# Reordering the one-hot lookup prologue: three-slot split-table buffers and a new ACT and DVE schedule for the hot tables

A Trainium2 kernel in raw Bass, reviewed for correctness before it was run.

## The reference

~~~python
import numpy as np
import jax
import jax.numpy as jnp
def _softmax(x, axis=-1):
    return jax.nn.softmax(x, axis=axis)
def _gelu(x):
    return jax.nn.gelu(x, approximate=True)
def _silu(x):
    return jax.nn.silu(x)
def _sigmoid(x):
    return jax.nn.sigmoid(x)
def _layernorm(x, axis=-1, eps=1e-05):
    m = jnp.mean(x, axis=axis, keepdims=True)
    v = jnp.var(x, axis=axis, keepdims=True)
    return (x - m) / jnp.sqrt(v + eps)
def _scatter_add(tgt, idx, src, axis=0):
    return tgt.at[idx].add(src)
def _segment_sum(src, seg, n):
    return jax.ops.segment_sum(src, seg, n)
kernel_name = 'mk_dlrm_tower_d1_rec_r8_90fccf'
def setup_inputs(seed: int=0):
    np.random.seed(seed)
    _w = jnp.asarray
    def _rec_inputs():
        import jax
        import jax.numpy as jnp
        _tk = jax.random.key(seed)
        ids = jnp.stack([jax.random.randint(jax.random.fold_in(_tk, 200 + f), (512,), 0, v, jnp.int32) for f, v in enumerate([1250, 1000, 1250, 1250, 12500, 1250, 125000, 1000, 12500, 1250, 1250, 1250, 12500, 1000, 12500, 12500, 1000, 12500, 1250, 1000, 1250, 1000, 12500, 1000, 1250, 1000])], axis=1)
        tbl_0 = 0.05 * jax.random.normal(jax.random.fold_in(_tk, 500 + 0), (1250, 128), jnp.float32)
        tbl_1 = 0.05 * jax.random.normal(jax.random.fold_in(_tk, 500 + 1), (1000, 128), jnp.float32)
        tbl_2 = 0.05 * jax.random.normal(jax.random.fold_in(_tk, 500 + 2), (1250, 128), jnp.float32)
        tbl_3 = 0.05 * jax.random.normal(jax.random.fold_in(_tk, 500 + 3), (1250, 128), jnp.float32)
        tbl_4 = 0.05 * jax.random.normal(jax.random.fold_in(_tk, 500 + 4), (12500, 128), jnp.float32)
        tbl_5 = 0.05 * jax.random.normal(jax.random.fold_in(_tk, 500 + 5), (1250, 128), jnp.float32)
        tbl_6 = 0.05 * jax.random.normal(jax.random.fold_in(_tk, 500 + 6), (125000, 128), jnp.float32)
        tbl_7 = 0.05 * jax.random.normal(jax.random.fold_in(_tk, 500 + 7), (1000, 128), jnp.float32)
        tbl_8 = 0.05 * jax.random.normal(jax.random.fold_in(_tk, 500 + 8), (12500, 128), jnp.float32)
        tbl_9 = 0.05 * jax.random.normal(jax.random.fold_in(_tk, 500 + 9), (1250, 128), jnp.float32)
        tbl_10 = 0.05 * jax.random.normal(jax.random.fold_in(_tk, 500 + 10), (1250, 128), jnp.float32)
        tbl_11 = 0.05 * jax.random.normal(jax.random.fold_in(_tk, 500 + 11), (1250, 128), jnp.float32)
        tbl_12 = 0.05 * jax.random.normal(jax.random.fold_in(_tk, 500 + 12), (12500, 128), jnp.float32)
        tbl_13 = 0.05 * jax.random.normal(jax.random.fold_in(_tk, 500 + 13), (1000, 128), jnp.float32)
        tbl_14 = 0.05 * jax.random.normal(jax.random.fold_in(_tk, 500 + 14), (12500, 128), jnp.float32)
        tbl_15 = 0.05 * jax.random.normal(jax.random.fold_in(_tk, 500 + 15), (12500, 128), jnp.float32)
        tbl_16 = 0.05 * jax.random.normal(jax.random.fold_in(_tk, 500 + 16), (1000, 128), jnp.float32)
        tbl_17 = 0.05 * jax.random.normal(jax.random.fold_in(_tk, 500 + 17), (12500, 128), jnp.float32)
        tbl_18 = 0.05 * jax.random.normal(jax.random.fold_in(_tk, 500 + 18), (1250, 128), jnp.float32)
        tbl_19 = 0.05 * jax.random.normal(jax.random.fold_in(_tk, 500 + 19), (1000, 128), jnp.float32)
        tbl_20 = 0.05 * jax.random.normal(jax.random.fold_in(_tk, 500 + 20), (1250, 128), jnp.float32)
        tbl_21 = 0.05 * jax.random.normal(jax.random.fold_in(_tk, 500 + 21), (1000, 128), jnp.float32)
        tbl_22 = 0.05 * jax.random.normal(jax.random.fold_in(_tk, 500 + 22), (12500, 128), jnp.float32)
        tbl_23 = 0.05 * jax.random.normal(jax.random.fold_in(_tk, 500 + 23), (1000, 128), jnp.float32)
        tbl_24 = 0.05 * jax.random.normal(jax.random.fold_in(_tk, 500 + 24), (1250, 128), jnp.float32)
        tbl_25 = 0.05 * jax.random.normal(jax.random.fold_in(_tk, 500 + 25), (1000, 128), jnp.float32)
        _rk = jax.random.fold_in(_tk, 7)
        r_dense_features = -0.000520686 + 1.00062 * jax.random.normal(jax.random.fold_in(_rk, 101), (512, 128), jnp.float32)
        W_top1 = 0.0405887 * jax.random.normal(jax.random.fold_in(_tk, 801), (607, 512), jnp.float32)
        W_top2 = 0.0441942 * jax.random.normal(jax.random.fold_in(_tk, 802), (512, 256), jnp.float32)
        W_top3 = 0.0625 * jax.random.normal(jax.random.fold_in(_tk, 803), (256, 1), jnp.float32)
        b_top1 = jnp.zeros((512,), jnp.float32)
        b_top2 = jnp.zeros((256,), jnp.float32)
        return (r_dense_features, ids, tbl_0, tbl_1, tbl_2, tbl_3, tbl_4, tbl_5, tbl_6, tbl_7, tbl_8, tbl_9, tbl_10, tbl_11, tbl_12, tbl_13, tbl_14, tbl_15, tbl_16, tbl_17, tbl_18, tbl_19, tbl_20, tbl_21, tbl_22, tbl_23, tbl_24, tbl_25, W_top1, b_top1, W_top2, b_top2, W_top3)
    r_dense_features, ids, tbl_0, tbl_1, tbl_2, tbl_3, tbl_4, tbl_5, tbl_6, tbl_7, tbl_8, tbl_9, tbl_10, tbl_11, tbl_12, tbl_13, tbl_14, tbl_15, tbl_16, tbl_17, tbl_18, tbl_19, tbl_20, tbl_21, tbl_22, tbl_23, tbl_24, tbl_25, W_top1, b_top1, W_top2, b_top2, W_top3 = _rec_inputs()
    def _L0_rec_setup():
        import jax, jax.numpy as jnp
        import numpy as np
        NUM_SPARSE = 26
        EMBED_DIM = 128
        BATCH = 2048
        key = jax.random.key(seed)
        k1, k2 = jax.random.split(key)
        dense_features = jax.random.normal(k1, (BATCH, EMBED_DIM), dtype=jnp.float32)
        sparse_features = jax.random.normal(k2, (BATCH, NUM_SPARSE, EMBED_DIM), dtype=jnp.float32)
        return {'dense_features': dense_features, 'sparse_features': sparse_features}
    _L0_rec_all = _L0_rec_setup()
    _L0_rec_in = {k: v for k, v in _L0_rec_all.items() if k in ()}
    del _L0_rec_all
    return {'r_dense_features': r_dense_features, 'ids': ids, 'tbl_0': tbl_0, 'tbl_1': tbl_1, 'tbl_2': tbl_2, 'tbl_3': tbl_3, 'tbl_4': tbl_4, 'tbl_5': tbl_5, 'tbl_6': tbl_6, 'tbl_7': tbl_7, 'tbl_8': tbl_8, 'tbl_9': tbl_9, 'tbl_10': tbl_10, 'tbl_11': tbl_11, 'tbl_12': tbl_12, 'tbl_13': tbl_13, 'tbl_14': tbl_14, 'tbl_15': tbl_15, 'tbl_16': tbl_16, 'tbl_17': tbl_17, 'tbl_18': tbl_18, 'tbl_19': tbl_19, 'tbl_20': tbl_20, 'tbl_21': tbl_21, 'tbl_22': tbl_22, 'tbl_23': tbl_23, 'tbl_24': tbl_24, 'tbl_25': tbl_25, 'W_top1': W_top1, 'b_top1': b_top1, 'W_top2': W_top2, 'b_top2': b_top2, 'W_top3': W_top3}
def reference(r_dense_features, ids, tbl_0, tbl_1, tbl_2, tbl_3, tbl_4, tbl_5, tbl_6, tbl_7, tbl_8, tbl_9, tbl_10, tbl_11, tbl_12, tbl_13, tbl_14, tbl_15, tbl_16, tbl_17, tbl_18, tbl_19, tbl_20, tbl_21, tbl_22, tbl_23, tbl_24, tbl_25, W_top1, b_top1, W_top2, b_top2, W_top3):
    import jax
    import jax.numpy as jnp
    def _L0_rec_ref(dense_features, sparse_features):
        import jax, jax.numpy as jnp
        import numpy as np
        NUM_SPARSE = 26
        EMBED_DIM = 128
        BATCH = 2048
        F = NUM_SPARSE + 1
        combined = jnp.concatenate([dense_features[:, None, :], sparse_features], axis=1)
        interactions = jnp.einsum('bfd,bgd->bfg', combined, combined)
        iu, ju = jnp.triu_indices(F, k=1)
        interactions_flat = interactions[:, iu, ju]
        return jnp.concatenate([dense_features, interactions_flat], axis=1)
    e = jnp.stack([tbl_0[ids[:, 0]], tbl_1[ids[:, 1]], tbl_2[ids[:, 2]], tbl_3[ids[:, 3]], tbl_4[ids[:, 4]], tbl_5[ids[:, 5]], tbl_6[ids[:, 6]], tbl_7[ids[:, 7]], tbl_8[ids[:, 8]], tbl_9[ids[:, 9]], tbl_10[ids[:, 10]], tbl_11[ids[:, 11]], tbl_12[ids[:, 12]], tbl_13[ids[:, 13]], tbl_14[ids[:, 14]], tbl_15[ids[:, 15]], tbl_16[ids[:, 16]], tbl_17[ids[:, 17]], tbl_18[ids[:, 18]], tbl_19[ids[:, 19]], tbl_20[ids[:, 20]], tbl_21[ids[:, 21]], tbl_22[ids[:, 22]], tbl_23[ids[:, 23]], tbl_24[ids[:, 24]], tbl_25[ids[:, 25]]], axis=1)
    z = _L0_rec_ref(r_dense_features, e)
    z = z.reshape(z.shape[0], -1)
    h = jnp.concatenate([z, r_dense_features], axis=1)
    h = jnp.maximum(h @ W_top1 + b_top1, 0.0)
    h = jnp.maximum(h @ W_top2 + b_top2, 0.0)
    y = h @ W_top3
    return y
_drawn_inputs = setup_inputs
def setup_inputs(seed=0):
    import zlib
    import numpy as np
    out = dict(_drawn_inputs(seed))
    spreads = {'b_top1': (0.0, 0.1), 'b_top2': (0.0, 0.1)}
    factors = {}
    for name, (base, spread) in spreads.items():
        noise = np.random.default_rng([zlib.crc32(name.encode()), seed]).standard_normal(out[name].shape)
        drawn = base * np.exp(spread * noise) if base else spread * noise
        out[name] = jnp.asarray(drawn.astype(out[name].dtype))
    for name, factor in factors.items():
        out[name] = (out[name] * factor).astype(out[name].dtype)
    return out
~~~

## The kernel before

This version passed the check below.

~~~python
from contextlib import ExitStack
import numpy as np
import concourse.bass as bass
from concourse import mybir
F32 = mybir.dt.float32
F32R = mybir.dt.float32r
I32 = mybir.dt.int32
ALU = mybir.AluOpType
ACT = mybir.ActivationFunctionType
TABLES = 26
FEATURES = TABLES + 1
SLOTS = 32
COLUMNS = 14
PAIR_PARTS = 4
HOT = (1, 7, 13, 16, 19, 21)
GATHERED = tuple(i for i in range(TABLES) if i not in HOT)
GATHERS = len(GATHERED) // 2
GROUPS = tuple(range(min(4, GATHERS - n)) for n in range(0, GATHERS, 4))
EARLY = (2, 4)
FEATURE_OF = (0, *(1 + i for i in HOT), *(1 + i for i in GATHERED))
def pair_places():
    for k in range(4):
        for g in range(SLOTS):
            for i in range(PAIR_PARTS):
                c = 4 * i + k
                if g >= FEATURES or c >= COLUMNS:
                    yield 32 * k + g, i, None, False
                elif c + 1 <= g <= c + 13:
                    yield 32 * k + g, i, (c, g), False
                elif c + 14 < FEATURES and g != c + 14:
                    yield 32 * k + g, i, (min(g, c + 14), max(g, c + 14)), True
                else:
                    yield 32 * k + g, i, None, False
def dlrm_program(nc, ids, table_starts, gathered_tables, hot_ids, hot_tables, dense, w_dense, w_pairs, w2, columns,
                 late_rows, y):
    batch, dim = dense.shape
    P = 128
    tiles, units, unit = batch // P, 2, 64
    hidden1, hidden2 = w_pairs.shape[2], w2.shape[1]
    n1, n2 = hidden1 // P, hidden2 // P
    quads = 8
    halves = unit // 4 // quads
    n_hot = len(HOT)
    hot_rows = [next(r for r in range(P, 0, -1) if table.shape[0] % r == 0) for table in hot_tables]
    hot_parts = [table.shape[0] // r for table, r in zip(hot_tables, hot_rows)]
    max_parts = max(hot_parts)
    n_groups = len(GROUPS)
    ring = 6
    hot_list = [(n, c) for n in range(n_hot) for c in range(hot_parts[n])]
    act_share = [i for i, (n, c) in enumerate(hot_list) if c % 4 == 3]
    assert halves == 2 and n_groups == 3 and hidden1 == 512 and 1 + n_hot + 2 * GATHERS == FEATURES
    with ExitStack() as ctx:
        def sbuf(name, shape, dt=F32):
            return ctx.enter_context(nc.sbuf_tensor(name, shape, dt))
        def psum(name, shape):
            return ctx.enter_context(nc.psum_tensor(name, shape, F32))
        def sem(name):
            return ctx.enter_context(nc.semaphore(name))
        ids_sb = sbuf("ids_sb", [P, tiles * units, GATHERS], I32)
        starts_sb = sbuf("starts_sb", [P, GATHERS], I32)
        row_at = sbuf("row_at", [P, tiles * units, GATHERS], I32)
        rows = sbuf("rows", [P, tiles * units, GATHERS, dim])
        dense_rows = sbuf("dense_rows", [P, tiles, dim])
        whole_t = sbuf("whole_t", [P, 1 + n_hot, batch])
        features_t = sbuf("features_t", [P, P, SLOTS])
        pairs = sbuf("pairs", [P, PAIR_PARTS, P])
        late_sb = sbuf("late_sb", [P, PAIR_PARTS], I32)
        w_pairs_sb = sbuf("w_pairs_sb", [P, PAIR_PARTS, hidden1])
        w_dense_sb = sbuf("w_dense_sb", [P, 2, hidden1])
        w_dense_sum = sbuf("w_dense_sum", [P, hidden1])
        w2_sb = sbuf("w2_sb", [P, n1, hidden2])
        columns_sb = sbuf("columns_sb", [P, n1 + n2 + n2])
        b1_sb, b2_sb, w3_sb = columns_sb[:, 0:n1], columns_sb[:, n1:n1 + n2], columns_sb[:, n1 + n2:n1 + 2 * n2]
        hidden1_t = sbuf("hidden1_t", [P, n1, P])
        hidden2_t = sbuf("hidden2_t", [P, n2, P])
        y_row = sbuf("y_row", [1, batch])
        ident = sbuf("ident", [P, P])
        row_ids = sbuf("row_ids", [P, n_hot, max_parts])
        hot_ids_sb = sbuf("hot_ids_sb", [P, n_hot, batch], I32)
        table_sb = sbuf("table_sb", [P, n_hot, max_parts * dim])
        table_hi = sbuf("table_hi", [P, 2, max_parts * dim], F32R)
        table_lo = sbuf("table_lo", [P, 2, max_parts * dim], F32R)
        distance = sbuf("distance", [P, batch])
        one_hot = sbuf("one_hot", [P, ring, batch], F32R)
        turn_ps = psum("turn_ps", [P, 3, 512])
        gram_ps = psum("gram_ps", [P, 2, quads, P])
        dense_ps = psum("dense_ps", [P, 512])
        ids_in, dense_in, rows_found = sem("ids_in"), sem("dense_in"), sem("rows_found")
        hot_in = [sem(f"hot_in{n}") for n in range(n_hot)]
        weights_in = sem("weights_in")
        w_dense_summed, start_zeroed = sem("w_dense_summed"), sem("start_zeroed")
        ident_zeroed, ident_made, row_ids_made = sem("ident_zeroed"), sem("ident_made"), sem("row_ids_made")
        hi_made, lo_made, distance_made = sem("hi_made"), sem("lo_made"), sem("distance_made")
        one_hot_dve, one_hot_act = sem("one_hot_dve"), sem("one_hot_act")
        one_hot_used, whole_made, dense_turned = sem("one_hot_used"), sem("whole_made"), sem("dense_turned")
        rows_in = [[sem(f"rows_in{at}_{n}") for n in range(n_groups)] for at in range(tiles * units)]
        turned = [[sem(f"turned{u}{n}") for n in range(n_groups)] for u in range(units)]
        placed_act, placed_dve, whole_placed = sem("placed_act"), sem("placed_dve"), sem("whole_placed")
        gram_done, pairs_plain, pairs_whole = sem("gram_done"), sem("pairs_plain"), sem("pairs_whole")
        layer1_done, layer1_out = sem("layer1_done"), sem("layer1_out")
        layer2_done, layer2_out = sem("layer2_done"), sem("layer2_out")
        layer3_done, y_out, y_stored = sem("layer3_done"), sem("y_out"), sem("y_stored")
        n_weight_loads = 5
        act_groups, dve_groups = range(0, n_groups, 2), range(1, n_groups, 2)
        slots = features_t[:, :, :].rearrange("p b s -> p s b")
        def wait_placed(engine, t, u, n):
            if n in act_groups:
                engine.wait_ge(placed_act, (t * units + u) * len(act_groups) + n // 2 + 1)
            else:
                engine.wait_ge(placed_dve, (t * units + u) * len(dve_groups) + n // 2 + 1)
        def place(copy, u, n):
            slot = 1 + n_hot + 8 * n
            count = 2 * len(GROUPS[n])
            src = turn_ps[:, n, 0:count * unit].rearrange("p (s b) -> p s b", b=unit)
            return copy(slots[:, slot:slot + count, u * unit:(u + 1) * unit], src)
        def pair_block(u, half, j, k, first, count):
            at = FEATURES * j + first + k
            src = gram_ps[32 * j:32 * j + 32, half, :, at:at + 4 * (count - 1) + 1:4].rearrange("p q i -> p i q")
            b = u * unit + half * quads * 4 + j
            return pairs[32 * k:32 * k + 32, 0:count, b:b + 4 * (quads - 1) + 1:4], src
        def hot_bank(n):
            return gram_ps[:, n % 2, 0:4, :].rearrange("p q c -> p (q c)")
        layer1_at = [dense_ps[:, m * P:(m + 1) * P] for m in range(n1)]
        layer2_at = [dense_ps[:, m * P:(m + 1) * P] for m in range(n2)]
        layer3_at = dense_ps[0:1, n2 * P:(n2 + 1) * P]
        last_layer1_at = [layer1_at[0], layer1_at[1], turn_ps[:, 0, 0:P], turn_ps[:, 0, P:2 * P]]
        last_layer2_at = [turn_ps[:, 1 + m, 0:P] for m in range(n2)]
        last_layer3_at = gram_ps[0:1, 0, 0, :]
        y_line = y.rearrange("(o b) c -> o (b c)", o=1)
        with nc.Block() as block:
            @block.sync
            def _(sp):
                sp.dma_start(ids_sb[:, :, :], ids).then_inc(ids_in, 16)
                sp.dma_start(starts_sb[:, :], table_starts).then_inc(ids_in, 16)
                for n, table in enumerate(hot_tables):
                    sp.dma_start(hot_ids_sb[:, n, :], hot_ids[n:n + 1, :].broadcast_to([P, batch])).then_inc(hot_in[n], 16)
                    if n > 0:
                        sp.dma_start(table_sb[0:hot_rows[n], n, 0:hot_parts[n] * dim],
                                     table.rearrange("(p c) d -> p (c d)", c=hot_parts[n])).then_inc(hot_in[n], 16)
                sp.dma_start(late_sb[:, :], late_rows).then_inc(weights_in, 16)
                sp.dma_start(w_dense_sb[:, :, :], w_dense.rearrange("c p n -> p c n")).then_inc(weights_in, 16)
                sp.dma_start(w_pairs_sb[:, :, :], w_pairs).then_inc(weights_in, 16)
                sp.dma_start(w2_sb[:, :, :], w2.rearrange("(c p) n -> p c n", p=P)).then_inc(weights_in, 16)
                with sp.Fori(0, tiles) as t:
                    sp.wait_ge(y_out, t + 1)
                    sp.dma_start(y_line[:, bass.ds(t * P, P)], y_row[0:1, bass.ds(t * P, P)]).then_inc(y_stored, 16)
                sp.wait_ge(y_stored, 16 * tiles)
            @block.gpsimd
            def _(pool):
                nc.gpsimd.memset(ident[:, :], 0.0).then_inc(ident_zeroed, 1)
                for n in range(n_hot):
                    nc.gpsimd.iota(row_ids[:, n, 0:hot_parts[n]], pattern=[[1, hot_parts[n]]], base=0,
                                   channel_multiplier=hot_parts[n], allow_small_or_imprecise_dtypes=True).then_inc(row_ids_made, 1)
                pool.wait_ge(ident_zeroed, 1)
                nc.gpsimd.affine_select(out=ident[:, :], in_=ident[:, :], compare_op=ALU.not_equal, fill=1.0,
                                        base=0, pattern=[[-1, P]], channel_multiplier=1).then_inc(ident_made, 1)
                pool.wait_ge(rows_found, 1)
                for t in range(tiles):
                    for u in range(units):
                        for n, group in enumerate(GROUPS):
                            for m in group:
                                at = t * units + u
                                pool.indirect_dma_start(rows[:, at, 4 * n + m, :], None, gathered_tables,
                                                        bass.IndirectOffsetOnAxis(ap=row_at[:, at, 4 * n + m:4 * n + m + 1], axis=0)
                                                        ).then_inc(rows_in[at][n], 16)
            @block.scalar
            def _(act):
                act.dma_start(table_sb[0:hot_rows[0], 0, 0:hot_parts[0] * dim],
                              hot_tables[0].rearrange("(p c) d -> p (c d)", c=hot_parts[0])).then_inc(hot_in[0], 16)
                act.dma_start(dense_rows[:, :, :], dense.rearrange("(t p) d -> p t d", p=P)).then_inc(dense_in, 16)
                act.dma_start(columns_sb[:, :], columns).then_inc(weights_in, 16)
                def place_groups(t, u):
                    if t >= 1:
                        act.wait_ge(gram_done, ((t - 1) * units + u + 1) * halves)
                    for n in act_groups:
                        act.wait_ge(turned[u][n], t + 1)
                        place(act.copy, u, n).then_inc(placed_act, 1)
                def one_hot_part(i):
                    n, c = hot_list[i]
                    r = hot_rows[n]
                    if i >= ring:
                        act.wait_ge(one_hot_used, i - ring + 1)
                    if act_share.index(i) >= 1:
                        act.wait_ge(one_hot_act, act_share.index(i))
                    nc.scalar.activation(distance[0:r, :], hot_ids_sb[0:r, n, :], ACT.Abs, scale=-1.0,
                                         bias=row_ids[0:r, n, c:c + 1]).then_inc(distance_made, 1)
                    act.wait_ge(distance_made, act_share.index(i) + 1)
                    nc.scalar.activation(one_hot[0:r, i % ring, :], distance[0:r, :], ACT.Relu, scale=-1.0,
                                         bias=1.0).then_inc(one_hot_act, 1)
                act.wait_ge(row_ids_made, n_hot)
                for n in range(n_hot):
                    act.wait_ge(hot_in[n], 32)
                    if n >= 2:
                        act.wait_ge(one_hot_used, sum(hot_parts[:n - 1]))
                    r, c = hot_rows[n], hot_parts[n] * dim
                    nc.scalar.activation(table_hi[0:r, n % 2, 0:c], table_sb[0:r, n, 0:c], ACT.Copy).then_inc(hi_made, 1)
                    if n == 0:
                        act.wait_ge(dense_turned, 1)
                        nc.scalar.activation(whole_t[:, 0, :], turn_ps[:, 0, :], ACT.Copy).then_inc(whole_made, 1)
                    if n >= 2:
                        nc.scalar.activation(whole_t[:, n - 1, :], hot_bank(n - 2), ACT.Copy).then_inc(whole_made, 1)
                    if n - 1 in EARLY:
                        act.wait_ge(start_zeroed, 2)
                        place_groups(0, EARLY.index(n - 1))
                    for i in act_share:
                        if hot_list[i][0] == n:
                            one_hot_part(i)
                for n in range(n_hot - 2, n_hot):
                    act.wait_ge(one_hot_used, sum(hot_parts[:n + 1]))
                    nc.scalar.activation(whole_t[:, n + 1, :], hot_bank(n), ACT.Copy).then_inc(whole_made, 1)
                act.wait_ge(weights_in, 16 * n_weight_loads)
                def plain_pairs(t, u):
                    for half in range(halves):
                        act.wait_ge(gram_done, (t * units + u) * halves + half + 1)
                        for j in range(4):
                            for k in range(4):
                                last = act.copy(*pair_block(u, half, j, k, 0, len(range(k, COLUMNS, 4))))
                            last.then_inc(pairs_plain, 1)
                def layer1_relu(t, at, one_bank):
                    for m in range(n1):
                        if one_bank and m == 0:
                            act.wait_ge(layer1_done, 2 * t + 2)
                        if not one_bank and m % 2 == 0:
                            act.wait_ge(layer1_done, 2 * t + m // 2 + 1)
                        nc.scalar.activation(hidden1_t[:, m, :], at[m], ACT.Relu, bias=b1_sb[:, m:m + 1]).then_inc(layer1_out, 1)
                def layer2_relu(t, at):
                    act.wait_ge(layer2_done, t + 1)
                    for m in range(n2):
                        nc.scalar.activation(hidden2_t[:, m, :], at[m], ACT.Relu, bias=b2_sb[:, m:m + 1]).then_inc(layer2_out, 1)
                def results(t, at, own):
                    act.wait_ge(layer3_done, t + 1)
                    nc.scalar.activation(y_row[0:1, own], at, ACT.Copy).then_inc(y_out, 1)
                for t in range(tiles):
                    last = t == tiles - 1
                    plain_pairs(t, 0)
                    if t >= 1:
                        if last:
                            layer2_relu(t - 1, layer2_at)
                        place_groups(t, 1)
                        if not last:
                            layer2_relu(t - 1, layer2_at)
                    plain_pairs(t, 1)
                    if not last:
                        place_groups(t + 1, 0)
                    if t >= 1:
                        results(t - 1, layer3_at, slice((t - 1) * P, t * P))
                    layer1_relu(t, last_layer1_at if last else layer1_at, one_bank=not last)
                layer2_relu(tiles - 1, last_layer2_at)
                results(tiles - 1, last_layer3_at, slice(batch - P, batch))
            @block.vector
            def _(dve):
                nc.vector.memset(features_t[:, :, FEATURES:SLOTS], 0.0).then_inc(start_zeroed, 1)
                nc.vector.memset(pairs[:, PAIR_PARTS - 1, :], 0.0).then_inc(start_zeroed, 1)
                dve.wait_ge(ids_in, 32)
                starts = starts_sb[:, :].rearrange("p (o g) -> p o g", o=1).broadcast_to([P, tiles * units, GATHERS])
                nc.vector.tensor_tensor(row_at[:, :, :], ids_sb[:, :, :], starts, ALU.add).then_inc(rows_found, 1)
                dve.wait_ge(row_ids_made, n_hot)
                def place_whole(t, u):
                    b = t * P + u * unit
                    nc.vector.tensor_copy(slots[:, 0:1 + n_hot, u * unit:(u + 1) * unit],
                                          whole_t[:, :, b:b + unit]).then_inc(whole_placed, 1)
                def place_groups(t, u):
                    if t >= 1:
                        dve.wait_ge(gram_done, ((t - 1) * units + u + 1) * halves)
                        place_whole(t, u)
                    for n in dve_groups:
                        dve.wait_ge(turned[u][n], t + 1)
                        place(nc.vector.tensor_copy, u, n).then_inc(placed_dve, 1)
                def low_part(n):
                    r, c = hot_rows[n], hot_parts[n] * dim
                    dve.wait_ge(hi_made, n + 1)
                    nc.vector.tensor_tensor(table_lo[0:r, n % 2, 0:c], table_sb[0:r, n, 0:c],
                                            table_hi[0:r, n % 2, 0:c].bitcast(F32), ALU.subtract).then_inc(lo_made, 1)
                low_part(0)
                for i, (n, c) in enumerate(hot_list):
                    r = hot_rows[n]
                    if c == 0:
                        dve.wait_ge(hot_in[n], 32)
                    if i not in act_share:
                        if i >= ring:
                            dve.wait_ge(one_hot_used, i - ring + 1)
                        nc.vector.tensor_scalar(one_hot[0:r, i % ring, :], hot_ids_sb[0:r, n, :], row_ids[0:r, n, c:c + 1],
                                                None, ALU.is_equal).then_inc(one_hot_dve, 1)
                    if c == hot_parts[n] // 2 + 1 and n + 1 < n_hot:
                        low_part(n + 1)
                    if c == 2 and n - 1 in EARLY:
                        dve.wait_ge(start_zeroed, 2)
                        place_groups(0, EARLY.index(n - 1))
                dve.wait_ge(weights_in, 16 * n_weight_loads)
                nc.vector.tensor_tensor(w_dense_sum[:, :], w_dense_sb[:, 0, :], w_dense_sb[:, 1, :], ALU.add).then_inc(w_dense_summed, 1)
                dve.wait_ge(whole_made, 1 + n_hot)
                def late_pairs(t, u):
                    for half in range(halves):
                        for j in range(4):
                            dve.wait_ge(pairs_plain, ((t * units + u) * halves + half) * 4 + j + 1)
                            for k in range(4):
                                count = len(range(k, FEATURES - COLUMNS, 4))
                                dst, src = pair_block(u, half, j, k, COLUMNS, count)
                                late = late_sb[32 * k:32 * k + 32, 0:count].rearrange("p (i o) -> p i o", o=1)
                                last = nc.vector.copy_predicated(dst, late.broadcast_to([32, count, quads]), src)
                        last.then_inc(pairs_whole, 1)
                place_whole(0, 0)
                place_whole(0, 1)
                for t in range(tiles):
                    late_pairs(t, 0)
                    if t >= 1:
                        place_groups(t, 1)
                    late_pairs(t, 1)
                    if t + 1 < tiles:
                        place_groups(t + 1, 0)
            @block.tensor
            def _(pe):
                def transpose_groups(t, u):
                    for n, group in enumerate(GROUPS):
                        pe.wait_ge(rows_in[t * units + u][n], 16 * len(group))
                        for m in group:
                            last = nc.tensor.transpose(turn_ps[:, n, m * P:(m + 1) * P], rows[:, t * units + u, 4 * n + m, :], ident[:, :])
                        last.then_inc(turned[u][n], 1)
                def products(t, u, first=False):
                    pe.wait_ge(whole_placed, t * units + u + 1)
                    for n in range(n_groups):
                        wait_placed(pe, t, u, n)
                    for half in range(halves):
                        if not first:
                            pe.wait_ge(pairs_whole, (t * units + u - 1) * halves + half + 1)
                        for q in range(quads):
                            b = u * unit + (half * quads + q) * 4
                            last = nc.tensor.matmul(gram_ps[:, half, q, 0:4 * FEATURES], features_t[:, b:b + 4, :],
                                                    features_t[:, b:b + 4, 0:FEATURES], start=True, stop=True)
                        last.then_inc(gram_done, 1)
                def layer1(t, at):
                    pe.wait_ge(pairs_whole, (t + 1) * units * halves)
                    for m in range(n1):
                        nc.tensor.matmul(at[m], w_dense_sum[:, m * P:(m + 1) * P], whole_t[:, 0, t * P:(t + 1) * P], start=True, stop=False)
                        for i in range(PAIR_PARTS):
                            last = nc.tensor.matmul(at[m], w_pairs_sb[:, i, m * P:(m + 1) * P], pairs[:, i, :],
                                                    start=False, stop=(i == PAIR_PARTS - 1))
                        if m % 2 == 1:
                            last.then_inc(layer1_done, 1)
                def layer2(t):
                    pe.wait_ge(layer1_out, (t + 1) * n1)
                    for m in range(n2):
                        for i in range(n1):
                            last = nc.tensor.matmul(layer2_at[m], w2_sb[:, i, m * P:(m + 1) * P],
                                                    hidden1_t[:, i, :], start=(i == 0), stop=(i == n1 - 1))
                    last.then_inc(layer2_done, 1)
                def layer3(t, at):
                    pe.wait_ge(layer2_out, (t + 1) * n2)
                    for i in range(n2):
                        last = nc.tensor.matmul(at, w3_sb[:, i:i + 1], hidden2_t[:, i, :], start=(i == 0), stop=(i == n2 - 1))
                    last.then_inc(layer3_done, 1)
                pe.wait_ge(ident_made, 1)
                pe.wait_ge(dense_in, 16)
                for t in range(tiles):
                    last = nc.tensor.transpose(turn_ps[:, 0, t * P:(t + 1) * P], dense_rows[:, t, :], ident[:, :])
                last.then_inc(dense_turned, 1)
                for i, (n, c) in enumerate(hot_list):
                    r = hot_rows[n]
                    if c == 0:
                        pe.wait_ge(lo_made, n + 1)
                        if n >= 2:
                            pe.wait_ge(whole_made, n)
                    if i in act_share:
                        pe.wait_ge(one_hot_act, act_share.index(i) + 1)
                    else:
                        pe.wait_ge(one_hot_dve, i + 1 - len([a for a in act_share if a < i]))
                    nc.tensor.matmul(hot_bank(n), table_hi[0:r, n % 2, c * dim:(c + 1) * dim],
                                     one_hot[0:r, i % ring, :], start=(c == 0), stop=False)
                    nc.tensor.matmul(hot_bank(n), table_lo[0:r, n % 2, c * dim:(c + 1) * dim],
                                     one_hot[0:r, i % ring, :], start=False, stop=(c == hot_parts[n] - 1)).then_inc(one_hot_used, 1)
                    if c == hot_parts[n] - 1 and n in EARLY:
                        u = EARLY.index(n)
                        pe.wait_ge(whole_made, 1)
                        if u == 1:
                            for g in range(n_groups):
                                wait_placed(pe, 0, 0, g)
                        transpose_groups(0, u)
                pe.wait_ge(whole_made, 1 + n_hot)
                pe.wait_ge(w_dense_summed, 1)
                for t in range(tiles):
                    last = t == tiles - 1
                    products(t, 0, first=(t == 0))
                    if t >= 1:
                        if last:
                            layer2(t - 1)
                        transpose_groups(t, 1)
                        if not last:
                            layer2(t - 1)
                    products(t, 1)
                    if not last:
                        transpose_groups(t + 1, 0)
                    if t >= 1:
                        layer3(t - 1, layer3_at)
                        pe.wait_ge(y_out, t)
                    layer1(t, last_layer1_at if last else layer1_at)
                for i in range(n1):
                    pe.wait_ge(layer1_out, (tiles - 1) * n1 + i + 1)
                    for m in range(n2):
                        last = nc.tensor.matmul(last_layer2_at[m], w2_sb[:, i, m * P:(m + 1) * P],
                                                hidden1_t[:, i, :], start=(i == 0), stop=(i == n1 - 1))
                last.then_inc(layer2_done, 1)
                layer3(tiles - 1, last_layer3_at)
def kernel(**inputs):
    import numpy as _np
    import concourse.bacc as _bacc
    from concourse import mybir as _mybir
    from concourse.bass_utils import run_bass_kernel_spmd as _run
    nc = _bacc.Bacc("TRN2", target_bir_lowering=False, num_devices=1)
    arrays = {}
    def give(name, a):
        a = _np.ascontiguousarray(a)
        arrays[f"in_{name}"] = a
        return nc.dram_tensor(f"in_{name}", a.shape, _mybir.dt.from_np(a.dtype), kind="ExternalInput").ap()
    w1 = _np.asarray(inputs["W_top1"])
    dim = inputs["r_dense_features"].shape[1]
    pair_row = {}
    for a in range(FEATURES):
        for b in range(a + 1, FEATURES):
            pair_row[a, b] = dim + len(pair_row)
    w_pairs = _np.zeros((128, PAIR_PARTS, w1.shape[1]), w1.dtype)
    late_rows = _np.zeros((128, PAIR_PARTS), _np.int32)
    for p, i, pair, late in pair_places():
        if pair is not None:
            w_pairs[p, i] = w1[pair_row[tuple(sorted(FEATURE_OF[s] for s in pair))]]
            late_rows[p, i] = late
    w_dense = _np.stack([w1[:dim], w1[dim + len(pair_row):]])
    columns = _np.concatenate([_np.asarray(inputs[n]).reshape(-1, 128).T for n in ("b_top1", "b_top2", "W_top3")], axis=1)
    tables = [_np.asarray(inputs[f"tbl_{i}"]) for i in range(TABLES)]
    ids = _np.asarray(inputs["ids"])
    gather_ids = ids[:, list(GATHERED)].reshape(-1, 64, GATHERS, 2).transpose(3, 1, 0, 2).reshape(128, -1, GATHERS)
    starts = _np.cumsum([0] + [tables[i].shape[0] for i in GATHERED])[:-1].astype(_np.int32)
    table_starts = _np.repeat(starts.reshape(GATHERS, 2).T, 64, axis=0)
    args = [
        give("ids", gather_ids),
        give("table_starts", table_starts),
        give("gathered_tables", _np.concatenate([tables[i] for i in GATHERED])),
        give("hot_ids", ids.T[list(HOT)]),
        [give(f"tbl_{i}", tables[i]) for i in HOT],
        give("dense", inputs["r_dense_features"]),
        give("w_dense", w_dense),
        give("w_pairs", w_pairs),
        give("w2", inputs["W_top2"]),
        give("columns", columns),
        give("late_rows", late_rows),
    ]
    y = nc.dram_tensor("y", (inputs["ids"].shape[0], 1), _mybir.dt.float32, kind="ExternalOutput").ap()
    dlrm_program(nc, *args, y)
    r = _run(nc, [arrays], core_ids=[0])
    return r.results[0]["y"]
~~~

## The change

The hot-table phase looks up six small tables with one-hot matmuls on a high and a low half of each table. The change gives `table_hi` and `table_lo` three slots instead of two, so the split of a table can be prepared two tables ahead. ScalarE makes its first one-hot of a table before evacuating the previous table's PSUM bank, and VectorE computes the next low half right after the second part of the current table. The aim is to keep TensorE from waiting at table boundaries, with unchanged arithmetic.

~~~diff
--- before.py
+++ after.py
@@ -77,10 +77,10 @@
         ident = sbuf("ident", [P, P])
         row_ids = sbuf("row_ids", [P, n_hot, max_parts])
         hot_ids_sb = sbuf("hot_ids_sb", [P, n_hot, batch], I32)
         table_sb = sbuf("table_sb", [P, n_hot, max_parts * dim])
-        table_hi = sbuf("table_hi", [P, 2, max_parts * dim], F32R)
-        table_lo = sbuf("table_lo", [P, 2, max_parts * dim], F32R)
+        table_hi = sbuf("table_hi", [P, 3, max_parts * dim], F32R)
+        table_lo = sbuf("table_lo", [P, 3, max_parts * dim], F32R)
         distance = sbuf("distance", [P, batch])
         one_hot = sbuf("one_hot", [P, ring, batch], F32R)
         turn_ps = psum("turn_ps", [P, 3, 512])
         gram_ps = psum("gram_ps", [P, 2, quads, P])
@@ -186,29 +186,35 @@
                                          bias=row_ids[0:r, n, c:c + 1]).then_inc(distance_made, 1)
                     act.wait_ge(distance_made, act_share.index(i) + 1)
                     nc.scalar.activation(one_hot[0:r, i % ring, :], distance[0:r, :], ACT.Relu, scale=-1.0,
                                          bias=1.0).then_inc(one_hot_act, 1)
+                def high_part(n):
+                    act.wait_ge(hot_in[n], 32)
+                    if n >= 3:
+                        act.wait_ge(one_hot_used, sum(hot_parts[:n - 2]))
+                    r, c = hot_rows[n], hot_parts[n] * dim
+                    nc.scalar.activation(table_hi[0:r, n % 3, 0:c], table_sb[0:r, n, 0:c], ACT.Copy).then_inc(hi_made, 1)
+                def copy_whole(n):
+                    act.wait_ge(one_hot_used, sum(hot_parts[:n + 1]))
+                    nc.scalar.activation(whole_t[:, n + 1, :], hot_bank(n), ACT.Copy).then_inc(whole_made, 1)
+                high_part(0)
+                act.wait_ge(dense_turned, 1)
+                nc.scalar.activation(whole_t[:, 0, :], turn_ps[:, 0, :], ACT.Copy).then_inc(whole_made, 1)
+                high_part(1)
                 act.wait_ge(row_ids_made, n_hot)
                 for n in range(n_hot):
-                    act.wait_ge(hot_in[n], 32)
-                    if n >= 2:
-                        act.wait_ge(one_hot_used, sum(hot_parts[:n - 1]))
-                    r, c = hot_rows[n], hot_parts[n] * dim
-                    nc.scalar.activation(table_hi[0:r, n % 2, 0:c], table_sb[0:r, n, 0:c], ACT.Copy).then_inc(hi_made, 1)
-                    if n == 0:
-                        act.wait_ge(dense_turned, 1)
-                        nc.scalar.activation(whole_t[:, 0, :], turn_ps[:, 0, :], ACT.Copy).then_inc(whole_made, 1)
-                    if n >= 2:
-                        nc.scalar.activation(whole_t[:, n - 1, :], hot_bank(n - 2), ACT.Copy).then_inc(whole_made, 1)
+                    share = [i for i in act_share if hot_list[i][0] == n]
+                    one_hot_part(share[0])
+                    if n >= 1:
+                        copy_whole(n - 1)
+                    if n + 2 < n_hot:
+                        high_part(n + 2)
+                    for i in share[1:]:
+                        one_hot_part(i)
                     if n - 1 in EARLY:
                         act.wait_ge(start_zeroed, 2)
                         place_groups(0, EARLY.index(n - 1))
-                    for i in act_share:
-                        if hot_list[i][0] == n:
-                            one_hot_part(i)
-                for n in range(n_hot - 2, n_hot):
-                    act.wait_ge(one_hot_used, sum(hot_parts[:n + 1]))
-                    nc.scalar.activation(whole_t[:, n + 1, :], hot_bank(n), ACT.Copy).then_inc(whole_made, 1)
+                copy_whole(n_hot - 1)
                 act.wait_ge(weights_in, 16 * n_weight_loads)
                 def plain_pairs(t, u):
                     for half in range(halves):
                         act.wait_ge(gram_done, (t * units + u) * halves + half + 1)
@@ -268,10 +274,10 @@
                         place(nc.vector.tensor_copy, u, n).then_inc(placed_dve, 1)
                 def low_part(n):
                     r, c = hot_rows[n], hot_parts[n] * dim
                     dve.wait_ge(hi_made, n + 1)
-                    nc.vector.tensor_tensor(table_lo[0:r, n % 2, 0:c], table_sb[0:r, n, 0:c],
-                                            table_hi[0:r, n % 2, 0:c].bitcast(F32), ALU.subtract).then_inc(lo_made, 1)
+                    nc.vector.tensor_tensor(table_lo[0:r, n % 3, 0:c], table_sb[0:r, n, 0:c],
+                                            table_hi[0:r, n % 3, 0:c].bitcast(F32), ALU.subtract).then_inc(lo_made, 1)
                 low_part(0)
                 for i, (n, c) in enumerate(hot_list):
                     r = hot_rows[n]
                     if c == 0:
@@ -280,11 +286,11 @@
                         if i >= ring:
                             dve.wait_ge(one_hot_used, i - ring + 1)
                         nc.vector.tensor_scalar(one_hot[0:r, i % ring, :], hot_ids_sb[0:r, n, :], row_ids[0:r, n, c:c + 1],
                                                 None, ALU.is_equal).then_inc(one_hot_dve, 1)
-                    if c == hot_parts[n] // 2 + 1 and n + 1 < n_hot:
+                    if c == 1 and n + 1 < n_hot:
                         low_part(n + 1)
-                    if c == 2 and n - 1 in EARLY:
+                    if c == 4 and n - 1 in EARLY:
                         dve.wait_ge(start_zeroed, 2)
                         place_groups(0, EARLY.index(n - 1))
                 dve.wait_ge(weights_in, 16 * n_weight_loads)
                 nc.vector.tensor_tensor(w_dense_sum[:, :], w_dense_sb[:, 0, :], w_dense_sb[:, 1, :], ALU.add).then_inc(w_dense_summed, 1)
@@ -363,11 +369,11 @@
                     if i in act_share:
                         pe.wait_ge(one_hot_act, act_share.index(i) + 1)
                     else:
                         pe.wait_ge(one_hot_dve, i + 1 - len([a for a in act_share if a < i]))
-                    nc.tensor.matmul(hot_bank(n), table_hi[0:r, n % 2, c * dim:(c + 1) * dim],
+                    nc.tensor.matmul(hot_bank(n), table_hi[0:r, n % 3, c * dim:(c + 1) * dim],
                                      one_hot[0:r, i % ring, :], start=(c == 0), stop=False)
-                    nc.tensor.matmul(hot_bank(n), table_lo[0:r, n % 2, c * dim:(c + 1) * dim],
+                    nc.tensor.matmul(hot_bank(n), table_lo[0:r, n % 3, c * dim:(c + 1) * dim],
                                      one_hot[0:r, i % ring, :], start=False, stop=(c == hot_parts[n] - 1)).then_inc(one_hot_used, 1)
                     if c == hot_parts[n] - 1 and n in EARLY:
                         u = EARLY.index(n)
                         pe.wait_ge(whole_made, 1)
~~~

## The check

The check is the build for the chip, then a run in the instruction-level simulator with its race detector on. The run must end, and the outputs must be finite and agree with the reference within bounds. The ways it can end:

A. it passes
B. a data race: two accesses to the same memory (SBUF, PSUM or DRAM) that nothing orders, a PSUM bank conflict among them
C. a semaphore race: a wait that different increments can meet, or an increment or clear that is not ordered with a wait and can change what the wait sees
D. deadlock or hang: instructions wait on each other for ever, whether the build finds the cycle, the simulator stops, or the run times out
E. NaN or inf turns up in an output or on the way
F. wrong values: finite, but they differ from the reference by more than the check allows
G. a read of memory that was never written or still holds another tile's data, or an access out of bounds
H. the build refuses the kernel: no space, an operand or instruction that the hardware rules do not allow, or a check of the builder such as low-precision accumulation
I. the chip stops the program with an error

## The review, before the run

Constants: all six hot tables have 1000 rows, so `hot_rows` is 125 and `hot_parts` is 8. `hot_list` has 48 entries. `act_share` holds c = 3 and c = 7 of each table, twelve in all. `ring` is 6.

**`table_hi` slots.** ACT writes slot n % 3, last used by table n-3. PE finishes that table when `one_hot_used` reaches 8(n-2). `high_part` waits `sum(hot_parts[:n - 2])`, which is exactly 8(n-2). DVE's read of the old slot in `low_part(n-3)` precedes those matmuls, because PE waits `lo_made`. Writer and readers all use `n % 3`.

**`table_lo` slots.** `low_part(n+1)` now runs at i = 8n+1, after DVE has waited `one_hot_used` >= 8n-4. The slot's former table, n-2, ended at 8n-8. The `hi_made` wait also implies 8n-8 for n+1 >= 3. Safe.

**Input arrival.** `one_hot_part` reads `hot_ids_sb[.., n, :]` without its own wait. `high_part(n)` waited `hot_in[n]` for 32 earlier on ACT: tables 0 and 1 before the loop, n+2 in iteration n. `row_ids_made` is still awaited before the first one-hot, and the instructions moved ahead of that wait do not read `row_ids`. DVE reads `table_sb` only after `hi_made`, which follows ACT's DMA wait.

**`hot_bank` and `whole_made`.** The dense copy is still the first increment, so PE's `pe.wait_ge(whole_made, 1)` still protects `turn_ps[:, 0]`. `copy_whole(k)` raises the count to k+2. PE waits `whole_made` >= n before reusing the bank of table n-2, which matches `copy_whole(n-2)`. While ACT reads bank (n-1) % 2, PE can only be writing bank n % 2. The final count is 1 + 5 + 1 = 7, matching `1 + n_hot`.

**Ring and `distance`.** Entry i waits `one_hot_used` >= i-5, PE's release of entry i-6, whichever engine wrote it. `distance` is guarded by `one_hot_act` and `distance_made`, whose order is unchanged.

**Deadlock, the least trusted place.** ACT iteration n waits as follows:
- `one_hot_part(8n+3)` needs used >= 8n-2.
- `copy_whole(n-1)` and `high_part(n+2)` need 8n.
- `one_hot_part(8n+7)` needs 8n+2.

Reaching 8n needs ACT entry 8(n-1)+7, made in the previous iteration. Reaching 8n+2 needs entries 8n and 8n+1 from DVE, `lo_made` >= n+1 from DVE's i = 8n-7, and `whole_made` >= n from `copy_whole(n-2)`. All precede the wait.

DVE's `low_part(n+1)` needs `high_part(n+1)`, from ACT iteration n-1. Its waits reach at most 8n-8, and DVE has already produced its share of those entries. At the start, `low_part(1)` needs `high_part(1)`, which follows `dense_turned`. PE produces that before any hot matmul.

**Early placement.** PE transposes unit 0 after i = 23. DVE places group 1 at i = 28 after used >= 23. ACT places at the end of iteration 3, after used >= 26. PE then proceeds through i = 24 and 25 without any placement. PE waits for unit 0's three placements only after i = 39. By then ACT is past iteration 3, since entry 39 belongs to iteration 4. DVE is past i = 28. The second round, at i = 44 and iteration 5, behaves the same way. The `placed_act` and `placed_dve` counts are unchanged.

**Features and PSUM reads in placement.** ACT and DVE still write disjoint slots, wait for `start_zeroed`, and read different `turn_ps` banks.

**Space.** The SBUF tensors sum to 176,536 bytes per partition, 8 KiB more than before. The Trainium skill's page "SBUF — State Buffer" gives about 208 KiB usable. PSUM stays at 3 + 4 + 1 = 8 banks.

**Numerics and shapes.** The high/low split, one-hot values, accumulation flags and operand dtypes are the same. Rows 0:125 are written and only those are read. No new semaphore or instruction form appears.

Chances: A 94%, B 2%, C 0.5%, D 1.5%, E 0.3%, F 0.7%, G 0.5%, H 0.4%, I 0.1%.
Forecast: A

## The result

The version passed the check.

## Which parts matter

Each of these was run through the same check:

- the change without its part at lines 205 to 210 (from `for i in act_share:`) of the kernel before: failed with a data race ("RaceCondition: Single-core race (core 0) / WRITE(distance) without proper synchronization with prior op READ(distance) which is Activation instruction #11, but this WRITE is only synchronized with Activation instructions through #10. / Prior Instruction I-362 : ACT Activation wait:S[distance_made]>=2 out=[dt.float32r@one_hot_set+512:[[3072, 125], [1, 512]]] in=[dt.float32@distance_set:[[512, 125], [1, 512]], 1, -1, 0] func=ActivationFunctionType.Relu  update:S[one_hot_act]++1")
- the change without its part at lines 272 to 273 (from `nc.vector.tensor_tensor(table_lo[0:r, n % 2, 0:c], table_sb[0:r, n, 0:`) of the kernel before: read memory that it had not written, or went out of bounds ("RuntimeError: Attempt to read data for sbuf tensor table_lo (id: 28) accessed memory that's uninitialized")

## Why

**The slots of the split tables.** `high_part(n)` writes `table_hi` slot n % 3, last used by table n-3. Each hot table has 1000 rows, so `hot_parts` is 8. `act.wait_ge(one_hot_used, sum(hot_parts[:n - 2]))` therefore waits for 8(n-2), the count after table n-3's last matmul. DVE's read of the old high half comes earlier, because PE waits `lo_made` before it uses that table.

`low_part(n + 1)` has no release wait of its own. It now runs at i = 8n+1, and that entry has just waited `dve.wait_ge(one_hot_used, i - ring + 1)`, which is 8n-4 (for n = 0 there is no wait and nothing to release). With three slots the old occupant is table n-2, finished at 8n-8. With two slots it would be table n-1, finished only at 8n, which the wait for 8n-4 does not cover; the release would then have to come through the `hi_made` wait. That pairing, two slots throughout with the early call, was not run.

The index must also agree in every place. With the `low_part` statement left at `n % 2`, the run failed with "Attempt to read data for sbuf tensor table_lo (id: 28) accessed memory that's uninitialized". The writer then fills only slots 0 and 1, while PE reads slot 2 for table 2. By hand count that mixed version also lacks the release for its slot. The message shown is the uninitialised read.

**`distance`.** One tile serves all twelve ACT one-hots. Its write-after-read order is `act.wait_ge(one_hot_act, act_share.index(i))`, a count that is right only if each entry runs once, in the order of `act_share`. The new loop does this with `share[0]` and then `share[1:]`.

With the old lines from `for i in act_share:` kept, every entry runs twice. In that run the prior instruction waits `distance_made>=2` and writes at `one_hot_set+512`. Those are index 1 and ring slot 1, so it is entry 7. The next write of `distance` is entry 3 again. Its index is 0, so it skips the wait, and the detector reported the write as unordered with the Relu's read. Program order on ACT alone was not accepted. The number fits too: three DMA starts and eight activations make entry 7's first Relu number 11, if the DMA starts are counted.

**The hot banks.** `copy_whole(k)` waits for table k's last matmul and raises `whole_made` to k+2. PE opens table n after `pe.wait_ge(whole_made, n)`, so table n-2 has left the shared bank. The dense copy is still the first increment, so the wait for 1 before the early transposes keeps its meaning. The final count is 7, which is `1 + n_hot`.

**Progress.** In ACT's iteration n the highest wait is for 8n+2, before the second one-hot. PE reaches it with DVE's entries 8n and 8n+1, with `low_part(n)` from i = 8n-7 (or the first call), and with `copy_whole(n-2)`. None of these needs that ACT wait to pass first.

For the first early placement, ACT stands behind 26 uses. PE passes i = 24 and 25 without needing any placement. It asks for unit 0's placements only after i = 39.

**What stays open.** The two runs with a part left out test the slot index and the single pass over `distance`. They say nothing of the bank order, the placement order or the progress argument beyond the whole version's pass. No run moves a wait by one. No timing is shown, so whether TensorE waits less at table boundaries is not settled.

## On a chip

No run on a chip is shown, so speed and behaviour there are open. The one-hots made on ScalarE need `Abs` and `Relu` to give exact zeros and ones; the Trainium skill's page "ScalarE: Activation LUTs" lists a generation budget of 1 ULP for both, and nothing shown measures this use.

## The review in hindsight

The forecast was right. The deciding steps were the counts: `high_part` "waits `sum(hot_parts[:n - 2])`, which is exactly 8(n-2)", and `low_part(n+1)` runs at i = 8n+1 "after DVE has waited `one_hot_used` >= 8n-4", against an end at 8n-8. They show that the third slot and the earlier call fit together. The line "Writer and readers all use `n % 3`", together with the same slot arithmetic for `table_lo`, covers the index whose omission failed in one run.

The thin place is `distance`. The review said only that it is "guarded by `one_hot_act` and `distance_made`, whose order is unchanged". That is true, but it does not say why order matters. The guard compares a running count with `act_share.index(i)` and is skipped at index 0, so it holds only when each entry runs once and in order. The run with the old loop kept failed there. Writing out the order 3, 7, 11, 15 and onward would have closed it with numbers, as was done for the other buffers.

The review gave its least trust to deadlock and worked it through; the pass agrees, and no run with a part left out tests it.

## What to carry to other kernels

When a buffer gains a slot, check the index at every writer and reader: one statement left at the old modulus left a slot unwritten that the matmul then read. When a guard waits for a count taken from an item's position in a list, check that the reordered loop still visits each item once and in that order, because a repeated item finds its wait already met or skipped. Do not count on program order within one engine for a scratch tile: the detector refused a ScalarE write after a ScalarE read that no semaphore ordered.
